# A change to a kernel

A Trainium2 kernel in raw Bass. Each change is traced through the code before it is run; then its result is given, and at the end why.

## The inputs

From the reference program:

~~~python
kernel_name = 'mk_xattn_seq_d4_seqx_r8_53e653'
~~~

The reference program's inputs, by name, type and shape:

~~~text
x: float32 [32, 64, 256]
ctx_2048: float32 [32, 64, 256]
mask_Bx1xSxS2_ff0: float32 [32, 1, 64, 64]
mask_BxS2_ik0: int32 [32, 64]
L0_xattn_Wn: float32 [64, 64]
L0_xattn_bn: float32 [64]
L0_xattn_Wm: float32 [64, 64]
L0_xattn_bm: float32 [64]
L0_xattn_Wl: float32 [64, 64]
L0_xattn_bl: float32 [64]
L0_xattn_Wo: float32 [64, 64]
L0_xattn_bo: float32 [64]
L1_xattn_ln1_scale: float32 [256]
L1_xattn_ln1_offset: float32 [256]
L1_xattn_wq1: float32 [256, 2048]
L1_xattn_bq1: float32 [2048]
L1_xattn_wk1: float32 [256, 2048]
L1_xattn_bk1: float32 [2048]
L1_xattn_wv1: float32 [256, 2048]
L1_xattn_bv1: float32 [2048]
L1_xattn_wo1: float32 [2048, 256]
L1_xattn_bo1: float32 [256]
L1_xattn_bias_k1: float32 [1, 1, 16, 128]
L1_xattn_bias_v1: float32 [1, 1, 16, 128]
L1_xattn_ln2_scale: float32 [256]
L1_xattn_ln2_offset: float32 [256]
L1_xattn_wq2: float32 [256, 2048]
L1_xattn_bq2: float32 [2048]
L1_xattn_wk2: float32 [256, 2048]
L1_xattn_bk2: float32 [2048]
L1_xattn_wv2: float32 [256, 2048]
L1_xattn_bv2: float32 [2048]
L1_xattn_wo2: float32 [2048, 256]
L1_xattn_bo2: float32 [256]
L1_xattn_bias_k2: float32 [1, 1, 16, 128]
L1_xattn_bias_v2: float32 [1, 1, 16, 128]
L1_xattn_ln_mlp_scale: float32 [256]
L1_xattn_ln_mlp_offset: float32 [256]
L1_xattn_w_fc1: float32 [256, 1024]
L1_xattn_b_fc1: float32 [1024]
L1_xattn_w_fc2: float32 [1024, 256]
L1_xattn_b_fc2: float32 [256]
L2_xattn_Wq: float32 [256, 256]
L2_xattn_bq: float32 [256]
L2_xattn_Wk: float32 [256, 64]
L2_xattn_bk: float32 [64]
L2_xattn_Wv: float32 [256, 64]
L2_xattn_bv: float32 [64]
L2_xattn_Wo: float32 [256, 256]
L2_xattn_bo: float32 [256]
L2_xattn_gamma: float32 [256]
L2_xattn_beta: float32 [256]
L3_xattn_q_w: float32 [256, 256]
L3_xattn_q_b: float32 [256]
L3_xattn_kv_w: float32 [256, 512]
L3_xattn_kv_b: float32 [512]
L3_xattn_out_w: float32 [256, 256]
L3_xattn_out_b: float32 [256]
L3_xattn_postnorm_w: float32 [256]
L3_xattn_mlp_w1: float32 [256, 1024]
L3_xattn_mlp_b1: float32 [1024]
L3_xattn_mlp_w2: float32 [1024, 256]
L3_xattn_mlp_b2: float32 [256]
~~~

## The kernel

This version passes the check below. Parts that the changes do not touch are left out, as marked.

~~~python
import concourse.bass as bass
from concourse import mybir
from contextlib import ExitStack
import numpy as np
F32 = mybir.dt.float32
F32R = mybir.dt.float32r
I32 = mybir.dt.int32
ALU = mybir.AluOpType
ACT = mybir.ActivationFunctionType
X_AXIS = mybir.AxisListType.X
B, T, D = 32, 64, 256
P = 128
PAIRS = B * T // P
KT = D // P
TOK = B * T
BLK = 512
NBLK = TOK // BLK
PPB = BLK // P
H1, K1 = 16, 128
HG = 4
# ... lines 21 to 23 left out
BANK, PSUM_BANKS = 512, 8
ds = bass.ds
class Mem:
    def __init__(self, nc, tag, psum=None):
        self.nc, self.tag, self.psum, self.stack, self.banks, self.sems = nc, tag, psum, ExitStack(), 0, []
# ... lines 29 to 38 left out
    def sb(self, name, shape, dt=F32):
        return self.stack.enter_context(self.nc.sbuf_tensor(f"{self.tag}_{name}", shape, dt))
    def ps(self, name, shape=(P, 512)):
        size, at = int(np.prod(shape[1:])), self.banks * BANK
        self.banks += -(-size // BANK)
        assert self.banks <= PSUM_BANKS, name
        view = self.psum[0:shape[0], at:at + size]
        dims = " ".join(f"d{n}" for n in range(len(shape) - 1))
        sizes = {f"d{n}": s for n, s in enumerate(shape[1:])}
        return view.rearrange(f"p ({dims}) -> p {dims}", **sizes) if len(shape) > 2 else view
    def sem(self, name):
        self.sems.append(self.stack.enter_context(self.nc.semaphore(f"{self.tag}_{name}")))
        return self.sems[-1]
# ... lines 52 to 58 left out
def load(nc, sp, loads, arrived):
    if not loads:
        return
    with nc.allow_non_contiguous_dma(reason="biases of interleaved keys and values: 512 words"):
        for dst, src in loads:
            sp.dma_start(dst, src).then_inc(arrived, 16)
    sp.wait_ge(arrived, 16 * len(loads))
# ... lines 66 to 73 left out
        rows = m.sb("rows", [5 * H1, 2, P])
# ... lines 75 to 77 left out
        cols_ps = m.ps("cols_ps", (P, 2, 5 * H1))
# ... lines 79 to 86 left out
        rows_in, cols_psum = m.sem("rows_in"), m.sem("cols_psum")
# ... lines 88 to 111 left out
            def _(pool):
                pool.memset(G.ident[:, :], 0.0).then_inc(ident_zero, 1)
                pool.wait_ge(ident_zero, 1)
                pool.affine_select(out=G.ident[:, :], in_=G.ident[:, :], compare_op=ALU.not_equal, fill=1.0,
                                   base=0, pattern=[[-1, P]], channel_multiplier=1).then_inc(ident_made, 1)
                pool.memset(G.minus_half[:, :], -0.5).then_inc(half_made, 1)
                pool.wait_ge(half_made, 1)
                for t in range(2):
                    for half in range(2):
                        ps = slice(half * PAIRS // 2, (half + 1) * PAIRS // 2)
                        pool.wait_ge(mv_done[t], ps.stop)
                        pool.tensor_scalar(rstd[t][:, ps], mv[t][:, ps, 1], 1e-5, None, ALU.add).then_inc(eps_added[t], 1)
                        pool.wait_ge(eps_added[t], half + 1)
                        pool.tensor_tensor(rstd[t][:, ps], rstd[t][:, ps], G.minus_half[:, 0:PAIRS // 2], ALU.pow).then_inc(rstd_done[t], 1)
# ... lines 126 to 147 left out
            def _(act):
                for p in range(PAIRS):
                    act.wait_ge(transposed, p + 1)
                    act.activation(G.ctx_hi[:, :, p * P:(p + 1) * P], ctx_psum[p % 3][:, :, :], ACT.Copy).then_inc(hi_done, 1)
                act.wait_ge(shift_done, 1)
                for p in range(PAIRS):
                    act.activation(G.xn[:, PAIRS + p, :], G.ctx_tok[:, p, :], ACT.Identity,
                                   bias=shift[:, p:p + 1], scale=rstd[0][:, p:p + 1])
# ... lines 156 to 203 left out
        s_ps = [m.ps(f"s_ps{i}", (P, 2, D)) for i in range(2)]
        t_ps = [m.ps(f"t_ps{i}", (P, 2, D)) for i in range(2)]
        o_ps = m.ps("o_ps", (P, D))
        c_fixed, mix_psum, mix_done, s_psum = (m.sem(n) for n in ("c_fixed", "mix_psum", "mix_done", "s_psum"))
        max_done, exp_done, rsum_done, prob_done = (m.sem(n) for n in ("max_done", "exp_done", "rsum_done", "prob_done"))
        t_psum, t_act, t_dve = (m.sem(n) for n in ("t_psum", "t_act", "t_dve"))
        y_psum, y_done, o_psum, x_done = (m.sem(n) for n in ("y_psum", "y_done", "o_psum", "x_done"))
# ... lines 211 to 213 left out
            def _(pool):
                def body(j, front, back):
                    for q in range(2):
                        if front:
                            u = 2 * j + q
                            if back:
                                pool.wait_ge(y_psum, u - 1)
                            pool.tensor_copy(c_fix[q][:, :], G.ctx_tok[:, ds(u, 1), :]).then_inc(c_fixed, 1)
                body(0, True, False)
                with pool.Fori(1, STEPS) as j:
                    body(j, True, True)
# ... lines 225 to 335 left out
def phase_features(nc, G, tag, src, dst_hi, dst_lo, kind, eps=0.0, scale=None, offset=None,
                   update=False, mlp=None, loads=(), have_stats=True,
                   attention=None):
# ... lines 339 to 355 left out
        arrived = m.sem("arrived")
        if attention:
            i_att, wo_dram, bo_dram = attention
            wo, bo = m.sb("wo", [P, H1, D]), m.sb("bo", [1, D])
# ... lines 360 to 494 left out
                def normalize(b):
                    dve.wait_ge(rstd_done, b + 1)
                    dve.wait_ge(mv_done, PPB * (b + 1))
                    for p in range(PPB * b, PPB * (b + 1)):
                        if kind == "ln":
                            dve.tensor_scalar(normed[:, p, :], src[:, p, :], mv[:, p, 0:1], rstd[:, p:p + 1],
                                              ALU.subtract, ALU.mult).then_inc(normed_done, 1)
                        else:
                            dve.tensor_scalar(normed[:, p, :], src[:, p, :], rstd[:, p:p + 1], None,
                                              ALU.mult).then_inc(normed_done, 1)
# ... lines 505 to 530 left out
class Operands:
    pass
# ... lines 533 to 539 left out
    w.loads = [(w.stage_qk[:, h, n, :, :], w.qk_dram[n][:, :, h * K1:(h + 1) * K1]) for h in range(2) for n in range(2)] + \
              [(w.stage_vo[:, :].rearrange("p (k n) -> p k n", k=KT), w.v_dram[:, :, 0:HG * K1])]
    return w
def phase_layer1_attention(nc, A, G, i, w):
    NI = NG * NBLK
    KP = T + 1
    CHUNKS = HG * PPB
    GROUPS = ((0, 6), (6, 12), (12, 16))
# ... lines 548 to 551 left out
        k_sb = m.sb("k_sb", [P, HG, 2 * PPB, KP])
        v_sb = m.sb("v_sb", [P, PPB, HG * K1])
        pt = m.sb("pt", [P, HG, 2, 2, 2, T])
# ... lines 555 to 560 left out
        rmax, rsum, rinv = (m.sb(n, [P, CHUNKS]) for n in ("rmax", "rsum", "rinv"))
        bp_t = m.sb("bp_t", [P, 2, 2, 2, T])
        q_ps, k_ps = m.ps("q_ps"), m.ps("k_ps")
        s_ps = [m.ps(f"s_ps{n}", (P, b - a, KP)) for n, (a, b) in enumerate(GROUPS)]
        t_ps = [m.ps(f"t_ps{n}", (P, 2, 2, P)) for n in range(2)]
        o_full = m.ps("o_ps")
        v_ps = [q_ps, k_ps]
        flat = [t[:, :, :, :].rearrange("p h a n -> p (h a n)") for t in t_ps]
        c_ps = [q_ps, k_ps, flat[0], flat[1]]
        o_ps = [o_full[:, 0:D], flat[1][:, 0:D]]
# ... lines 571 to 575 left out
        q_psum, k_psum, v_psum, s_psum, t_psum, c_psum, o_psum, bt_psum = (m.sem(n) for n in
            ("q_psum", "k_psum", "v_psum", "s_psum", "t_psum", "c_psum", "o_psum", "bt_psum"))
# ... lines 578 to 580 left out
        max_done, shifted, exp_done, sum_done, inv_done, prob_ready = (m.sem(n) for n in
            ("max_done", "shifted", "exp_done", "sum_done", "inv_done", "prob_ready"))
# ... lines 583 to 587 left out
            def _(sp):
                for g in range(NG):
                    for h in range(2 if g == 0 else 0, HG):
                        sp.wait_ge(wqk_ready, HG * g + h - 1)
                        for n in range(2):
                            head = HG * g + h
                            sp.dma_start(stage_qk[:, h % 2, n, :, :],
                                         w.qk_dram[n][:, :, head * K1:(head + 1) * K1]).then_inc(qk_in[h % 2], 16)
                    if g:
                        sp.wait_ge(wo_ready, g)
                        sp.dma_start(stage_vo[:, :].rearrange("p (k n) -> p k n", k=KT),
                                     w.v_dram[:, :, HG * K1 * g:HG * K1 * (g + 1)]).then_inc(vo_in, 16)
                    sp.wait_ge(wv_ready, g + 1)
                    sp.dma_start(stage_vo[:, :].rearrange("p (h n) -> p h n", h=HG),
                                 w.o_dram[:, HG * g:HG * (g + 1), :]).then_inc(vo_in, 16)
# ... lines 603 to 705 left out
                def context(j):
                    for copied in v_ready:
                        pe.wait_ge(copied, 2 * j + 2)
                    pe.wait_ge(q_ready, HG * min(j + 2, NI))
                    pe.wait_ge(k_ready, HG * min(j + 2, NI))
                    for h in range(HG):
                        pe.wait_ge(pt_ready, 4 * j + 2 * (h // 2) + 2 if h < 2 else 4 * j + 4)
                        for p in range(PPB):
                            mm = pe.matmul(c_ps[h][:, p * P:(p + 1) * P], v_sb[:, p, h * K1:(h + 1) * K1],
                                           pt[:, h, p // 2, p % 2, :, :].rearrange("p u t -> p (u t)"), start=True, stop=True)
                        mm.then_inc(c_psum, 1)
# ... lines 717 to 756 left out
                def exponent(j, group):
                    a, b = GROUPS[group]
                    act.wait_ge(shifted, len(GROUPS) * j + group + 1)
                    act.activation(soft[:, a:b, :], soft[:, a:b, :], ACT.Exp, scale=q_scale).then_inc(exp_done, 1)
# ... lines 761 to 817 left out
                def normalize(j, group):
                    a, b = GROUPS[group]
                    done = len(GROUPS) * j + group + 1
                    dve.wait_ge(exp_done, done)
                    dve.tensor_reduce(rsum[:, a:b], soft[:, a:b, :], X_AXIS, ALU.add).then_inc(sum_done, 1)
                    dve.wait_ge(sum_done, done)
                    dve.reciprocal(rinv[:, a:b], rsum[:, a:b]).then_inc(inv_done, 1)
                    dve.wait_ge(inv_done, done)
                    if j:
                        dve.wait_ge(t_psum, 2 * j)
                    dve.tensor_tensor(prob[:, a:b, :], soft[:, a:b, 0:T],
                                      rinv[:, a:b].unsqueeze(2).to_broadcast([P, b - a, T]), ALU.mult).then_inc(prob_ready, 1)
# ... lines 830 to 840 left out
                def add_output(j, p):
                    pair = PPB * (j % NBLK) + p
                    dve.wait_ge(o_psum, PPB * j + p + 1)
                    dve.tensor_tensor(G.x_res[:, pair, :], o_ps[p % 2], G.x_res[:, pair, :], ALU.add).then_inc(x_added, 1)
                    if last_group(j):
                        dve.wait_ge(x_added, PPB * j + p + 1)
                        dve.bn_stats(G.stats[:, pair, :], G.x_res[:, pair, :])
# ... lines 848 to 873 left out
    w.w_loads = [(w.w1[:, :, :], w1_dram.rearrange("(k p) n -> p k n", p=P)),
                 (w.w2[:, :, :], w2_dram.rearrange("(f p) n -> p f n", p=P))]
    w.small_loads = [(w.b1_rows[:, :], b1_dram.rearrange("(f p) -> f p", p=P)),
                     (w.b2[:, :], b2_dram.rearrange("(o n) -> o n", o=1).partition_broadcast(P))]
# ... lines 878 to 885 left out
def phase_mlp(nc, G, tag, feat_hi, feat_lo, w, func, join_context=False, loads=()):
# ... lines 887 to 895 left out
        arrived, b1_psum, b1_done, b2_added = (m.sem(n) for n in ("arrived", "b1_psum", "b1_done", "b2_added"))
        hid_psum, raw_done, hi_done, act_ready, out_psum, x_done = (m.sem(n) for n in
            ("hid_psum", "raw_done", "hi_done", "act_ready", "out_psum", "x_done"))
        with nc.Block() as block:
            @block.sync
            def _(sp):
                load(nc, sp, loads, arrived)
            @block.gpsimd
            def _(pool):
                for p in range(PAIRS):
                    pool.tensor_tensor(G.x_res[:, p, :], G.x_res[:, p, :], w.b2[:, :], ALU.add).then_inc(b2_added, 1)
                if join_context:
                    for k in range(KT):
                        for q in range(NBLK):
                            whole, hi, lo = (t[:, k, q * BLK:(q + 1) * BLK] for t in (G.ctx_f, G.ctx_hi, G.ctx_lo))
                            pool.tensor_tensor(whole, hi.bitcast(F32), lo.bitcast(F32), ALU.add)
# ... lines 912 to 949 left out
            def _(act):
                act.wait_ge(b1_psum, 1)
                act.activation(b1[:, :], hid_ps[0][:, 0:FT], ACT.Copy).then_inc(b1_done, 1)
                act.wait_ge(b1_done, 1)
                def block_of_tokens(j, first):
                    for f in range(FT):
                        n = FT * j + f
                        act.wait_ge(hid_psum, n + 1)
                        if not first or f >= 2:
                            act.wait_ge(act_ready, n - 1)
                        act.activation(act_raw[f % 2][:, :], hid_ps[f % RING][:, :], func, bias=b1[:, f:f + 1]).then_inc(raw_done, 1)
                block_of_tokens(0, True)
                with act.Fori(1, NBLK) as j:
                    block_of_tokens(j, False)
# ... lines 964 to 986 left out
MAKE_V, SCORE, EXP, NORMALIZE, TURN, VALUES, OUTPUT, ADD = 3, 2, 3, 4, 5, 6, 7, 7
# ... lines 988 to 993 left out
def narrow_operands(m, A, layer):
    two = layer == 2
    w = Operands()
    w.wq = m.sb(f"wq{layer}", [P, KT, D])
    w.wkv = m.sb(f"wkv{layer}", [P, KT, 2, 64] if two else [P, KT, 2 * D])
    w.wo = m.sb(f"wo{layer}", [P, KT, D])
    w.rows = m.sb(f"rows{layer}", [4 if two else 6, P])
    w.o_bias = m.sb(f"o_bias{layer}", [P, D])
    if not two:
        w.mask = m.sb(f"mask{layer}", [P, B * T], I32)
# ... lines 1004 to 1006 left out
        w.loads = [(w.rows[c:c + 1, 64 * g:64 * g + 64].rearrange("o (v d) -> o v d", d=8), q_bias[c:c + 1, g]) for c in range(2) for g in range(2)] + \
# ... lines 1008 to 1013 left out
        bias = name("bo")
    else:
        name = lambda n: A[f"L3_xattn_{n}"]
        kv_bias = name("kv_b").rearrange("(c p w) -> w c p", c=2, w=2)
        w.loads = [(w.rows[0:2, :], name("q_b").rearrange("(c p) -> c p", p=P)),
                   (w.rows[2:4, :], kv_bias[0]), (w.rows[4:6, :], kv_bias[1]),
                   (w.wq[:, :, :], name("q_w").rearrange("(k p) n -> p k n", p=P)),
                   (w.wkv[:, :, :], name("kv_w").rearrange("(k p) n -> p k n", p=P)),
                   (w.wo[:, :, :], name("out_w").rearrange("(k p) n -> p k n", p=P)),
                   (w.mask[:, :], A["mask_BxS2_ik0"].rearrange("(o b) t -> o (b t)", o=1).partition_broadcast(P))]
        bias = name("out_b")
    w.loads.append((w.o_bias[:, :], bias.rearrange("(o n) -> o n", o=1).partition_broadcast(P)))
    return w
def phase_narrow_attention(nc, A, G, layer, w, dst, loads=()):
    two = layer == 2
    GR, NK = (8, 64) if two else (4, 128)
    HD = 8 if two else 16
# ... lines 1031 to 1034 left out
    with Mem(nc, f"l{layer}", G.psum) as m:
        kv_cols = 64 if two else D
        BV = 3 if two else 4
        KC = P if two else D
        wq = m.sb("wq", [P, KT, D]) if two else w.wq
        wk = m.sb("wk", [P, KT, KC])
        wv = m.sb("wv", [P, KT, kv_cols])
        wo = w.wo
        cols = m.sb("cols", [P, 8])
        mask = m.sb("mask", [P, B, NK])
        spread = m.sb("spread", [P, 8])
        odd_even = m.sb("odd_even", [P, 2])
        q_bd = [m.sb(f"q_bd{n}", [P, 2, 2, P] if two else [P, 2, 2, 8 * T]) for n in range(2)]
# ... lines 1048 to 1052 left out
        pt = [m.sb(f"pt{n}", [P, 4, P]) for n in range(2)]
        ot = m.sb("ot", [P, 2, P])
        even_part = m.sb("even_part", [P, T])
        rmax, rsum, rinv = ([m.sb(f"{n}{r}", [P, GR]) for r in range(2)] for n in ("rmax", "rsum", "rinv"))
        s_ps = [m.ps(f"s_ps{n}") for n in range(2)]
        t_ps, c_ps, o_ps = m.ps("t_ps"), m.ps("c_ps", (P, P)), m.ps("o_ps", (P, D))
        q_ps = m.ps("q_ps", (P, 2, P))
        k_ps = m.ps("k_ps", (P, P) if two else (P, 2, 2, P))
        v_ps = m.ps("v_ps", (P, 1 if two else 2, kv_cols))
        mask_in, arrived, spread_made, q_zero, v_zero, bias_added = (m.sem(n) for n in
            ("mask_in", "arrived", "spread_made", "q_zero", "v_zero", "bias_added"))
        w_ready, cols_psum, cols_done, mask_done = (m.sem(n) for n in
            ("w_ready", "cols_psum", "cols_done", "mask_done"))
        vx_ready, q_psum, k_psum, v_psum, q_done, k_done, v_done = (m.sem(n) for n in
            ("vx_ready", "q_psum", "k_psum", "v_psum", "q_done", "k_done", "v_done"))
        s_psum, masked, max_done, shifted, exp_done, sum_done, inv_done, prob_ready = (m.sem(n) for n in
            ("s_psum", "masked", "max_done", "shifted", "exp_done", "sum_done", "inv_done", "prob_ready"))
        t_psum, pt_done, c_psum, even_done, ot_done, o_psum, x_done = (m.sem(n) for n in
# ... lines 1071 to 1074 left out
        with nc.Block() as block:
            @block.sync
            def _(sp):
                if two:
                    for g in range(2):
                        sp.dma_start(mask[64 * g:64 * g + 64, :, :],
                                     A["mask_Bx1xSxS2_ff0"].rearrange("b o q t -> q (b o) t")).then_inc(mask_in, 16)
                load(nc, sp, loads, arrived)
            @block.gpsimd
            def _(pool):
                pool.memset(spread[:, :], 1.0).then_inc(spread_made, 1)
                n = 1
                for base in (0, 64) if two else (0,):
                    for cm, b0, pat in ((1, -base, -HD), (-1, base + HD - 1, HD)):
                        pool.wait_ge(spread_made, n)
                        rows_ = slice(base, base + (64 if two else P))
                        pool.affine_select(out=spread[rows_, :], in_=spread[rows_, :], compare_op=ALU.is_ge, fill=0.0,
                                           base=b0 + cm * base, pattern=[[pat, 8]], channel_multiplier=cm).then_inc(spread_made, 1)
# ... lines 1093 to 1096 left out
                def body(j, front, back):
                    for i, at in unit_slots(j, front, back):
# ... lines 1099 to 1109 left out
                        if i == 1 and at(0):
                            pair = at(0)[0]
# ... lines 1112 to 1115 left out
            def _(pe):
# ... lines 1117 to 1120 left out
                def accumulate(out, products):
                    for n, (a, b) in enumerate(products):
                        mm = pe.matmul(out, a, b, start=(n == 0), stop=(n == len(products) - 1))
                    return mm
                def body(j, front, back):
                    for i, at in unit_slots(j, front, back):
# ... lines 1127 to 1134 left out
                        if at(SCORE):
                            pair, t, par = at(SCORE)
# ... lines 1137 to 1148 left out
                        if i == 0 and at(0):
                            pair = at(0)[0]
                            x_new, ctx = (t[:, :, ds(pair * P, P)] for t in (G.feat_f, G.ctx_f))
# ... lines 1152 to 1164 left out
                        if i == MAKE_V and at(MAKE_V):
                            pair = at(MAKE_V)[0]
# ... lines 1167 to 1171 left out
                            mm.then_inc(v_psum, 1)
                        if at(OUTPUT) and at(OUTPUT)[1] == UNITS - 1:
                            pair = at(OUTPUT)[0]
                            pe.wait_ge(ot_done, UNITS * (pair + 1))
                            pe.wait_ge(x_done, pair + 1)
                            accumulate(o_ps[:, :], [(ot[:, c, :], wo[:, c, :]) for c in range(KT)]).then_inc(o_psum, 1)
                        if at(VALUES):
                            pair, t, par = at(VALUES)
                            n, b, c = UNITS * pair + t, t // 2, t % 2
                            pe.wait_ge(pt_done, n + 1)
                            pe.wait_ge(v_done, pair + 1)
                            wait(pe, ot_done, n)
                            v = v_bd[par][:, b, :] if two else v_bd[par][:, b, c, :]
                            accumulate(c_ps[0:VR, :], [(v[:, VR * q:VR * (q + 1)], pt[t % 2][:, q, :]) for q in range(4)]).then_inc(c_psum, 1)
                skewed(pe, STEPS, body)
            @block.scalar
            def _(act):
                act.wait_ge(cols_psum, 1)
                n_rows = w.rows.shape[0]
                act.activation(cols[:, 0:n_rows], c_ps[:, 0:n_rows], ACT.Copy).then_inc(cols_done, 1)
                act.wait_ge(cols_done, 1)
# ... lines 1193 to 1196 left out
                def body(j, front, back):
                    for i, at in unit_slots(j, front, back):
                        if at(EXP):
                            act.wait_ge(shifted, number(at(EXP)) + 1)
                            tile = soft[at(EXP)[1]]
                            act.activation(tile[:, :, :], tile[:, :, :], ACT.Exp).then_inc(exp_done, 1)
                        if at(TURN):
                            act.wait_ge(t_psum, number(at(TURN)) + 1)
                            act.activation(pt[at(TURN)[1] % 2][:, :, :].rearrange("p q n -> p (q n)"), t_ps[:, :], ACT.Copy).then_inc(pt_done, 1)
                        prep, half = (at(0)[0], at(0)[2]) if at(0) else (None, None)
                        if prep is not None and i == 0 and two:
                            act.wait_ge(q_psum, prep + 1)
                            for c in range(2):
# ... lines 1210 to 1212 left out
                                a.then_inc(q_done, 1)
                        if prep is not None and i == 0 and not two:
                            act.wait_ge(k_psum, prep + 1)
# ... lines 1216 to 1218 left out
                            a.then_inc(k_done, 1)
                        if prep is not None and i == MAKE_V:
                            act.wait_ge(v_psum, prep + 1)
# ... lines 1222 to 1231 left out
                            a.then_inc(v_done, 1)
                        if at(VALUES):
                            n, b, c = number(at(VALUES)), at(VALUES)[1] // 2, at(VALUES)[1] % 2
                            act.wait_ge(c_psum, n + 1)
                            if two:
# ... lines 1237 to 1239 left out
                                a.then_inc(ot_done, 1)
                            else:
                                act.activation(even_part[:, :], c_ps[:, 0:T], ACT.Identity, bias=cols[:, BV + c:BV + c + 1],
                                               scale=odd_even[:, 0:1]).then_inc(even_done, 1)
                skewed(act, STEPS, body)
            @block.vector
            def _(dve):
                if two:
                    for n in range(2):
                        dve.memset(q_bd[n][:, :, :, :], 0.0).then_inc(q_zero, 1)
                for k in range(KT):
                    if two:
                        keys = w.wkv[:, k, 0, :].unsqueeze(1).to_broadcast([P, 2, 64])
# ... lines 1253 to 1256 left out
                    else:
                        kv = w.wkv[:, k, :].rearrange("p (c w) -> p w c", w=2)
                        values = kv[:, 1, :]
                        dve.tensor_copy(wk[:, k, :], kv[:, 0, :])
                    copied = dve.tensor_copy(wv[:, k, :], values)
                copied.then_inc(w_ready, 1)
                dve.memset(rmax[0][:, :], 0.0).then_inc(x_done, 1)
                dve.wait_ge(x_done, 1)
                if not two:
                    dve.wait_ge(spread_made, 3)
                    dve.tensor_reduce(odd_even[:, :], spread[:, :].rearrange("p (h e) -> p e h", e=2), X_AXIS, ALU.add).then_inc(mask_done, 1)
# ... lines 1268 to 1270 left out
                else:
                    dve.tensor_scalar(mask[:, :, 0:T], w.mask[:, :].rearrange("p (b t) -> p b t", b=B), 0, dropped,
                                      ALU.is_equal, ALU.mult).then_inc(mask_done, 1)
                    dve.wait_ge(mask_done, 2)
                dve.wait_ge(spread_made, 5 if two else 3)
                dve.wait_ge(cols_done, 1)
                def make_vx(prep):
                    wait(dve, v_psum, prep)
                    for k in range(KT):
                        for s, src in enumerate((G.ctx_f,) if two else (G.ctx_f, G.feat_f)):
                            tokens = src[:, k, ds(prep * P, P)]
# ... lines 1282 to 1286 left out
                def add_output(pair):
                    dve.wait_ge(o_psum, pair + 1)
                    dve.wait_ge(bias_added, pair + 1)
                    x = dst[:, ds(pair, 1), :]
                    dve.tensor_tensor(x, o_ps[:, :], x, ALU.add).then_inc(x_done, 1)
                def body(j, front, back):
                    for i, at in unit_slots(j, front, back):
                        prep, half = (at(0)[0], at(0)[2]) if at(0) else (None, None)
                        if at(NORMALIZE):
                            n, t = number(at(NORMALIZE)), at(NORMALIZE)[1]
                            dve.wait_ge(exp_done, n + 1)
                            dve.tensor_reduce(rsum[t % 2][:, :], soft[t][:, :, :], X_AXIS, ALU.add).then_inc(sum_done, 1)
                            dve.wait_ge(sum_done, n + 1)
                            wait(dve, prob_ready, n - 1)
                            dve.reciprocal(rinv[t % 2][:, :], rsum[t % 2][:, :]).then_inc(inv_done, 1)
                        if prep is not None and i == 2:
                            make_vx(prep)
                        if at(SCORE):
                            pair, t, _ = at(SCORE)
                            n, b = UNITS * pair + t, t // 2
                            s3 = s_ps[t % 2][:, :].rearrange("p (g t) -> p g t", g=GR)
                            dve.wait_ge(s_psum, n + 1)
                            wait(dve, prob_ready, n - 3)
                            dve.scalar_tensor_tensor(soft[t][:, :, :], s3, score_scale,
                                                     mask[:, ds(2 * pair + b, 1), :].to_broadcast([P, GR, NK]),
                                                     ALU.mult, ALU.add).then_inc(masked, 1)
                            dve.wait_ge(masked, n + 1)
                            wait(dve, shifted, n - 1)
                            dve.tensor_reduce(rmax[t % 2][:, :], soft[t][:, :, :], X_AXIS, ALU.max).then_inc(max_done, 1)
                        if prep is not None and i == 0 and two:
                            dve.wait_ge(k_psum, prep + 1)
                            dve.scalar_tensor_tensor(k_bd[half][:, :, :], k_ps[:, :].unsqueeze(1).to_broadcast([P, 8, P]),
                                                     cols[:, 2:3], spread[:, :].unsqueeze(2).to_broadcast([P, 8, P]),
                                                     ALU.add, ALU.mult).then_inc(k_done, 1)
                        if prep is not None and i < 2 and not two:
                            c = i
                            dve.wait_ge(q_psum, prep + 1)
                            for b in range(2):
                                q = dve.scalar_tensor_tensor(
                                    q_bd[half][:, c, b, :].rearrange("p (h t) -> p h t", h=8),
                                    q_ps[:, c, b * T:(b + 1) * T].unsqueeze(1).to_broadcast([P, 8, T]),
                                    cols[:, c:c + 1], spread[:, :].unsqueeze(2).to_broadcast([P, 8, T]),
                                    ALU.add, ALU.mult)
                            q.then_inc(q_done, 1)
                        if at(ADD) and at(ADD)[1] == UNITS - 1:
                            add_output(at(ADD)[0])
                        if at(VALUES) and not two:
                            n, b, c = number(at(VALUES)), at(VALUES)[1] // 2, at(VALUES)[1] % 2
                            dve.wait_ge(even_done, n + 1)
# ... lines 1336 to 1341 stand in the diff
    G = Global()
    with Mem(nc, "g") as m:
        G.psum = m.stack.enter_context(nc.psum_tensor("psum", [P, PSUM_BANKS * BANK], F32))
        G.x_res = m.sb("x_res", [P, PAIRS, D])
        G.ident = m.sb("ident", [P, P])
        G.minus_half = m.sb("minus_half", [P, 2 * PAIRS])
        G.stats = m.sb("stats", [P, PAIRS, 6])
        G.ctx_f = m.sb("ctx_f", [P, KT, TOK])
        layer2 = narrow_operands(m, A, 2)
        with Mem(nc, "split") as ms:
            G.ctx_hi = ms.sb("ctx_hi", [P, KT, TOK], F32R)
            G.ctx_lo = ms.sb("ctx_lo", [P, KT, TOK], F32R)
            G.cols = ms.sb("cols", [P, 2, 5 * H1])
            G.bvo = ms.sb("bvo", [P, D])
            with Mem(nc, "c") as mc:
                G.ctx_tok = mc.sb("ctx_tok", [P, PAIRS, D])
                G.w_t = mc.sb("w_t", [P, 4, P])
                G.bias0 = mc.sb("bias0", [P, 4])
                G.obias = mc.sb("obias", [P, 1])
                G.xn = mc.sb("xn", [P, 2 * PAIRS, D])
                phase_setup(nc, A, G)
                phase_layer0(nc, A, G)
            G.bias_prob = ms.sb("bias_prob", [P, PAIRS, H1 + 1])
            feat = [ms.sb(n, [P, KT, TOK], F32R) for n in ("feat_hi", "feat_lo")]
            G.feat_hi, G.feat_lo = feat
            for i in (1, 2):
                with Mem(nc, f"w{i}") as mw:
                    w = attention_operands(mw, A, i)
                    phase_features(nc, G, f"ln{i}", G.x_res, *feat, "ln", 1e-5,
                                   A[f"L1_xattn_ln{i}_scale"], A[f"L1_xattn_ln{i}_offset"], loads=w.loads,
                                   attention=(i, A[f"L1_xattn_wo{i}"], A[f"L1_xattn_bo{i}"]))
                    phase_layer1_attention(nc, A, G, i, w)
            with Mem(nc, "m1") as mm:
                mlp = mlp_operands(mm, *(A[f"L1_xattn_{n}"] for n in ("w_fc1", "b_fc1", "w_fc2", "b_fc2")))
                mlp = mlp_split(mm, mlp, loaded=False)
                phase_features(nc, G, "ln3", G.x_res, *feat, "ln", 1e-5,
                               A["L1_xattn_ln_mlp_scale"], A["L1_xattn_ln_mlp_offset"], mlp=mlp)
                phase_mlp(nc, G, "mlp1", *feat, mlp, ACT.Gelu, join_context=True, loads=layer2.loads)
        attn_out = m.sb("attn_out", [P, PAIRS, D])
# ... lines 1381 to 1392 stand in the diff
            phase_features(nc, G, "rms", attn_out, *feat, "rms", 1e-6, A["L3_xattn_postnorm_w"], mlp=mlp, have_stats=False)
            phase_mlp(nc, G, "mlp3", *feat, mlp, ACT.Gelu_apprx_tanh)
        phase_store(nc, G.x_res, out)
def phase_store(nc, src, out):
    with Mem(nc, "st") as m:
        stored = m.sem("stored")
        with nc.Block() as block:
            @block.sync
            def _(sp):
                sp.dma_start(out.rearrange("(p b) t d -> (b t) p d", b=2), src[:, :, :]).then_inc(stored, 16)
                sp.wait_ge(stored, 16)
def kernel(**inputs):
    import numpy as _np
    import concourse.bacc as _bacc
    from concourse import mybir as _mybir
    from concourse.bass_utils import run_bass_kernel_spmd as _run
    nc = _bacc.Bacc("TRN2", target_bir_lowering=False, num_devices=1)
    arrays, args = {}, {}
    for name, value in inputs.items():
        a = _np.ascontiguousarray(value)
        arrays[f"in_{name}"] = a
        args[name] = nc.dram_tensor(f"in_{name}", a.shape, _mybir.dt.from_np(a.dtype), kind="ExternalInput").ap()
    out = nc.dram_tensor("out_0", (B, T, D), F32, kind="ExternalOutput").ap()
    build(nc, args, out)
    r = _run(nc, [arrays], core_ids=[0])
    return r.results[0]["out_0"]
~~~

## The check

Each version is built for the chip and then run in the instruction-level simulator with its race detector on. The run must end, and the outputs must be finite and agree with the reference within bounds. A version can fail by a data race, a semaphore race, a deadlock, NaN or inf, wrong values, a read of memory that it has not written, or a refusal by the build. The simulator fills memory that was never written with NaN and refuses most reads of bytes that still belong to an earlier tile. The race detector takes semaphore waits and drains, with what follows from them, as order. Queue order serves between TensorE's matmuls and transposes, except in the row-tile case below; on another engine it does not order a compute instruction's write after an earlier compute instruction's read, whatever the distance. It also counts as data races, when nothing orders them, two engines on one PSUM bank and 32-partition quadrant, reads included; two matmuls from different row tiles of one tiling mode into one bank and quadrant; and two Pool instructions in which different Q7 cores both read or both write the same 16 partitions, the cores being counted from each operand's start partition. A wait on an engine's compute instruction covers its earlier compute instructions. Most reads of SBUF or PSUM bytes last written under another tensor's name are refused, padding included.

## Change 1, to the kernel above

~~~diff
--- before.py
+++ after.py
@@ -1336,6 +1336,315 @@
                             dve.scalar_tensor_tensor(ot[:, c, b * T:(b + 1) * T], c_ps[:, T:2 * T], odd_even[:, 1:2],
                                                      even_part[:, :], ALU.mult, ALU.add).then_inc(ot_done, 1)
                 skewed(dve, STEPS, body)
+def latent_operands(m, A):
+    name = lambda n: A[f"L3_xattn_{n}"]
+    w = Operands()
+    w.wq, w.wkv, w.wo = m.sb("wq3", [P, KT, D]), m.sb("wkv3", [P, KT, 2 * D]), m.sb("wo3", [P, KT, D])
+    w.rows, w.o_bias = m.sb("rows3", [6, P]), m.sb("o_bias3", [P, D])
+    w.mask, w.mask_t = m.sb("mask3", [P, TOK], I32), m.sb("mask_t3", [T, B], I32)
+    kv_bias = name("kv_b").rearrange("(c p w) -> w c p", c=2, w=2)
+    mask = A["mask_BxS2_ik0"]
+    w.loads = [(w.rows[0:2, :], name("q_b").rearrange("(c p) -> c p", p=P)),
+               (w.rows[2:4, :], kv_bias[0]), (w.rows[4:6, :], kv_bias[1]),
+               (w.wq[:, :, :], name("q_w").rearrange("(k p) n -> p k n", p=P)),
+               (w.wkv[:, :, :], name("kv_w").rearrange("(k p) n -> p k n", p=P)),
+               (w.wo[:, :, :], name("out_w").rearrange("(k p) n -> p k n", p=P)),
+               (w.mask[:, :], mask.rearrange("(o b) t -> o (b t)", o=1).partition_broadcast(P)),
+               (w.mask_t[:, :], mask.rearrange("b t -> t b")),
+               (w.o_bias[:, :], name("out_b").rearrange("(o n) -> o n", o=1).partition_broadcast(P))]
+    return w
+def phase_latent_attention(nc, A, G, w, dst, loads=()):
+    NH, HD = 16, 16
+    TILES, ROWS = 4, 32
+    with Mem(nc, "l3", G.psum) as m:
+        wk, wv = m.sb("wk", [P, KT, D]), m.sb("wv", [P, KT, D])
+        cols, bv_wide = m.sb("cols", [P, 6]), m.sb("bv_wide", [P, KT, P])
+        masked, keep = m.sb("masked", [P, TOK]), m.sb("keep", [P, B])
+        spread, own, diag = m.sb("spread", [P, 8]), m.sb("own", [P, 2]), m.sb("diag", [P, 4])
+        pick = m.sb("pick", [P, P], F32R)
+        gap = m.sb("gap", [P, KT, P])
+        q_bd, k_sb = m.sb("q_bd", [P, 2, 2, 2, 2, T]), m.sb("k_sb", [P, 2, 2, 2, 2, T])
+        v_one = m.sb("v_one", [P, 2, 2, NH, HD + 1])
+        rmax, lift = m.sb("rmax", [P, TILES, ROWS]), m.sb("lift", [P, 4, P], F32R)
+        pt = m.sb("pt", [P, TILES, 2, 2, 2, T])
+        rinv, ctx_n, ot = m.sb("rinv", [P, NH]), m.sb("ctx_n", [P, NH, HD]), m.sb("ot", [P, 2, P])
+        s_ps = m.ps("s_ps", (P, TILES, 2, 2, P))
+        k_ps, v_ps, c_bank, q_bank = m.ps("k_ps", (P, 2, 2, P)), m.ps("v_ps", (P, 2, D)), m.ps("c_bank"), m.ps("q_bank")
+        c_ps = c_bank[:, 0:NH * (HD + 1)].rearrange("p (h d) -> p h d", h=NH)
+        ct_ps = c_bank[:, 0:D].rearrange("p (c n) -> p c n", c=2)
+        q_ps = q_bank[:, 0:D].rearrange("p (c n) -> p c n", c=2)
+        mt_ps, cols_ps, bias_ps = q_bank[:, D:D + P], q_bank[:, 0:6], c_bank[:, 0:D]
+        o_ps = k_ps[:, 0, :, :].rearrange("p s n -> p (s n)")
+        arrived, spread_made, own_made, diag_made, pick_made, rmax_zero = (m.sem(n) for n in
+            ("arrived", "spread_made", "own_made", "diag_made", "pick_made", "rmax_zero"))
+        w_ready, cols_psum, cols_done, bv_done, bias_psum, bias_done, masked_done, keep_done = (m.sem(n) for n in
+            ("w_ready", "cols_psum", "cols_done", "bv_done", "bias_psum", "bias_done", "masked_done", "keep_done"))
+        gap_step, chosen, ones_done, bias_added = (m.sem(n) for n in ("gap_step", "chosen", "ones_done", "bias_added"))
+        q_psum, k_psum, v_psum, q_done, k_done, v_done = (m.sem(n) for n in
+            ("q_psum", "k_psum", "v_psum", "q_done", "k_done", "v_done"))
+        a_psum, max_done, mt_psum, lift_done, b_psum, exp_done = (m.sem(n) for n in
+            ("a_psum", "max_done", "mt_psum", "lift_done", "b_psum", "exp_done"))
+        c_psum, inv_done, norm_done, ct_psum, ot_done, o_psum, x_done = (m.sem(n) for n in
+            ("c_psum", "inv_done", "norm_done", "ct_psum", "ot_done", "o_psum", "x_done"))
+        def there(pair):
+            return 0 <= pair < PAIRS
+        def batch(b):
+            return slice(T * b, T * b + T)
+        with nc.Block() as block:
+            @block.sync
+            def _(sp):
+                load(nc, sp, loads, arrived)
+            @block.gpsimd
+            def _(pool):
+                pool.memset(spread[:, :], 1.0).then_inc(spread_made, 1)
+                for n, (cm, b0, pat) in enumerate(((1, 0, -HD), (-1, HD - 1, HD))):
+                    pool.wait_ge(spread_made, n + 1)
+                    pool.affine_select(out=spread[:, :], in_=spread[:, :], compare_op=ALU.is_ge, fill=0.0,
+                                       base=b0, pattern=[[pat, 8]], channel_multiplier=cm).then_inc(spread_made, 1)
+                def choose(p):
+                    cols_ = slice(p * P, (p + 1) * P)
+                    ctx, x_new = G.ctx_f[:, :, cols_], G.feat_f[:, :, cols_]
+                    pool.tensor_tensor(gap[:, :, :], x_new, ctx, ALU.subtract).then_inc(gap_step, 1)
+                    pool.wait_ge(gap_step, 2 * p + 1)
+                    pool.tensor_tensor(gap[:, :, :], gap[:, :, :], masked[:, cols_].unsqueeze(1).to_broadcast([P, KT, P]),
+                                       ALU.mult).then_inc(gap_step, 1)
+                    pool.wait_ge(gap_step, 2 * p + 2)
+                    pool.tensor_tensor(ctx, ctx, gap[:, :, :], ALU.add).then_inc(chosen, 1)
+                    pool.wait_ge(chosen, p + 1)
+                def weigh(p):
+                    if p >= 2:
+                        pool.wait_ge(c_psum, p - 1)
+                    pool.tensor_copy(v_one[:, p % 2, :, :, HD:HD + 1], keep[:, 2 * p:2 * p + 2].unsqueeze(2).unsqueeze(3)
+                                     .to_broadcast([P, 2, NH, 1])).then_inc(ones_done, 1)
+                def residual(p):
+                    pool.tensor_tensor(dst[:, p, :], G.x_res[:, p, :], w.o_bias[:, :], ALU.add).then_inc(bias_added, 1)
+                pool.wait_ge(masked_done, 1)
+                choose(0)
+                choose(1)
+                pool.wait_ge(keep_done, 2)
+                pool.wait_ge(bias_done, 1)
+                for t in range(PAIRS):
+                    weigh(t)
+                    if there(t + 2):
+                        choose(t + 2)
+                    residual(t)
+            @block.tensor
+            def _(pe):
+                def accumulate(out, products):
+                    for n, (a, b) in enumerate(products):
+                        mm = pe.matmul(out, a, b, start=(n == 0), stop=(n == len(products) - 1))
+                    return mm
+                def keys(p):
+                    pe.wait_ge(chosen, p + 1)
+                    if p:
+                        pe.wait_ge(k_done, 2 * p)
+                    if p >= 4:
+                        pe.wait_ge(x_done, p - 3)
+                    for c in range(2):
+                        for s, tokens in enumerate((G.ctx_f, G.feat_f)):
+                            mm = accumulate(k_ps[:, c, s, :], [(wk[:, k, c * P:(c + 1) * P], tokens[:, k, p * P:(p + 1) * P])
+                                                               for k in range(KT)])
+                        mm.then_inc(k_psum, 1)
+                def queries(p):
+                    if p:
+                        pe.wait_ge(q_done, 2 * p)
+                    if p >= 2:
+                        pe.wait_ge(lift_done, p - 1)
+                    for c in range(2):
+                        mm = accumulate(q_ps[:, c, :], [(w.wq[:, k, c * P:(c + 1) * P], G.feat_f[:, k, p * P:(p + 1) * P])
+                                                        for k in range(KT)])
+                    mm.then_inc(q_psum, 1)
+                def own_rows(side, p, c, i, b):
+                    return side[ROWS * i:ROWS * (i + 1), p % 2, c, b, :, :].rearrange("p s t -> p (s t)")
+                def scores(p):
+                    pe.wait_ge(q_done, 2 * p + 2)
+                    pe.wait_ge(k_done, 2 * p + 2)
+                    if p:
+                        pe.wait_ge(exp_done, 2 * p)
+                    for b in range(2):
+                        for c in range(2):
+                            for i in range(TILES):
+                                mm = pe.matmul(s_ps[:, i, b, c, :], own_rows(q_bd, p, c, i, b),
+                                               own_rows(k_sb, p, c, i, b), start=True, stop=True)
+                    mm.then_inc(a_psum, 1)
+                def turn_max(p):
+                    pe.wait_ge(max_done, 2 * p + 2)
+                    pe.wait_ge(q_done, 2 * min(p + 2, PAIRS))
+                    pe.transpose(mt_ps, rmax[:, :, :].rearrange("p i r -> p (i r)"), G.ident[:, :]).then_inc(mt_psum, 1)
+                def turned_scores(p):
+                    pe.wait_ge(lift_done, p + 1)
+                    for i in range(TILES):
+                        rows = slice(ROWS * i, ROWS * (i + 1))
+                        pe.matmul(s_ps[:, i, :, :, :].rearrange("p b c n -> p (b c n)"), pick[rows, :],
+                                  lift[rows, :, :].rearrange("p s n -> p (s n)"), start=True, stop=False)
+                    for b in range(2):
+                        for c in range(2):
+                            for i in range(TILES):
+                                mm = pe.matmul(s_ps[:, i, b, c, :], own_rows(k_sb, p, c, i, b),
+                                               own_rows(q_bd, p, c, i, b), start=False, stop=True)
+                    mm.then_inc(b_psum, 1)
+                def values_in(p):
+                    if p:
+                        pe.wait_ge(v_done, 2 * p)
+                    for b in range(2):
+                        for k in range(KT):
+                            for s, tokens in enumerate((G.ctx_f, G.feat_f)):
+                                mm = pe.matmul(v_ps[T * s:T * s + T, b, :], tokens[:, k, p * P + T * b:p * P + T * b + T],
+                                               wv[:, k, :], start=(k == 0), stop=(k == KT - 1))
+                    mm.then_inc(v_psum, 1)
+                def context(p):
+                    pe.wait_ge(exp_done, 2 * p + 2)
+                    pe.wait_ge(v_done, 2 * p + 2)
+                    pe.wait_ge(ones_done, p + 1)
+                    if p:
+                        pe.wait_ge(ot_done, p)
+                    for h in range(NH):
+                        c, i, h2 = h // 8, h % 8 // 2, h % 2
+                        for b in range(2):
+                            mm = pe.matmul(c_ps[batch(b), h, :], pt[:, i, b, c, h2, :], v_one[:, p % 2, b, h, :], start=True, stop=True)
+                    mm.then_inc(c_psum, 1)
+                def turn_context(p):
+                    pe.wait_ge(norm_done, p + 1)
+                    for c in range(2):
+                        mm = pe.transpose(ct_ps[:, c, :], ctx_n[:, 8 * c:8 * c + 8, :].rearrange("p h d -> p (h d)"), G.ident[:, :])
+                    mm.then_inc(ct_psum, 1)
+                def outputs(p):
+                    pe.wait_ge(ot_done, p + 1)
+                    pe.wait_ge(k_done, 2 * min(p + 4, PAIRS))
+                    accumulate(o_ps, [(ot[:, c, :], w.wo[:, c, :]) for c in range(KT)]).then_inc(o_psum, 1)
+                pe.transpose(cols_ps, w.rows[:, :], G.ident[0:6, 0:6]).then_inc(cols_psum, 1)
+                pe.wait_ge(bv_done, 1)
+                accumulate(bias_ps, [(bv_wide[:, c, :], w.wo[:, c, :]) for c in range(KT)]).then_inc(bias_psum, 1)
+                pe.wait_ge(w_ready, 1)
+                pe.wait_ge(cols_done, 1)
+                pe.wait_ge(pick_made, 1)
+                keys(0)
+                queries(0)
+                pe.wait_ge(bias_done, 1)
+                for t in range(PAIRS + 3):
+                    if there(t - 1):
+                        scores(t - 1)
+                        values_in(t - 1)
+                    if there(t - 2):
+                        context(t - 2)
+                    if there(t - 1):
+                        turn_max(t - 1)
+                    if there(t - 3):
+                        outputs(t - 3)
+                    if there(t - 1):
+                        turned_scores(t - 1)
+                    if there(t + 1):
+                        keys(t + 1)
+                        queries(t + 1)
+                    if there(t - 2):
+                        turn_context(t - 2)
+            @block.scalar
+            def _(act):
+                def move_keys(p):
+                    for c in range(2):
+                        act.wait_ge(k_psum, 2 * p + c + 1)
+                        act.activation(k_sb[:, p % 2, c, :, :, :].rearrange("p b s t -> p s b t"),
+                                       k_ps[:, c, :, :].rearrange("p s (b t) -> p s b t", b=2), ACT.Identity, bias=cols[:, 2 + c:3 + c]).then_inc(k_done, 1)
+                def move_values(p):
+                    act.wait_ge(v_psum, p + 1)
+                    if p >= 2:
+                        act.wait_ge(c_psum, p - 1)
+                    for b in range(2):
+                        act.activation(v_one[:, p % 2, b, :, 0:HD], v_ps[:, b, :].rearrange("p (h d) -> p h d", h=NH), ACT.Copy,
+                                       scale=keep[:, 2 * p + b:2 * p + b + 1]).then_inc(v_done, 1)
+                def exponent(p):
+                    act.wait_ge(b_psum, p + 1)
+                    for n in (0, 2):
+                        act.activation(pt[:, n:n + 2, :, :, :, :].rearrange("p i b c h t -> p (i b c h t)"),
+                                       s_ps[:, n:n + 2, :, :, :].rearrange("p i b c n -> p (i b c n)"), ACT.Exp,
+                                       scale=1.0 / HD).then_inc(exp_done, 1)
+                act.wait_ge(cols_done, 1)
+                act.wait_ge(keep_done, 2)
+                move_keys(0)
+                for t in range(PAIRS + 1):
+                    if there(t - 1):
+                        move_values(t - 1)
+                        exponent(t - 1)
+                    if there(t + 1):
+                        move_keys(t + 1)
+            @block.vector
+            def _(dve):
+                def maxima(p):
+                    dve.wait_ge(a_psum, p + 1)
+                    for n in (0, 2):
+                        dve.tensor_reduce(rmax[:, n:n + 2, 0:4], s_ps[:, n:n + 2, :, :, :].rearrange("p i b c n -> p i (b c) n"),
+                                          X_AXIS, ALU.max, negate=True).then_inc(max_done, 1)
+                def lift_max(p):
+                    dve.wait_ge(mt_psum, p + 1)
+                    if p:
+                        dve.wait_ge(b_psum, p)
+                    dve.tensor_tensor(lift[:, :, :], mt_ps.unsqueeze(1).to_broadcast([P, 4, P]),
+                                      diag[:, :].unsqueeze(2).to_broadcast([P, 4, P]), ALU.mult).then_inc(lift_done, 1)
+                def normalize(p):
+                    dve.wait_ge(c_psum, p + 1)
+                    dve.reciprocal(rinv[:, :], c_ps[:, :, HD]).then_inc(inv_done, 1)
+                    dve.wait_ge(inv_done, p + 1)
+                    if p:
+                        dve.wait_ge(ct_psum, p)
+                    dve.tensor_tensor(ctx_n[:, :, :], c_ps[:, :, 0:HD], rinv[:, :].unsqueeze(2).to_broadcast([P, NH, HD]),
+                                      ALU.mult).then_inc(norm_done, 1)
+                def add_output(p):
+                    dve.wait_ge(o_psum, p + 1)
+                    dve.wait_ge(bias_added, p + 1)
+                    dve.tensor_tensor(dst[:, p, :], o_ps, dst[:, p, :], ALU.add).then_inc(x_done, 1)
+                def place_queries(p):
+                    dve.wait_ge(q_psum, p + 1)
+                    if p >= 2:
+                        dve.wait_ge(b_psum, p - 1)
+                    for c in range(2):
+                        for b in range(2):
+                            placed = dve.scalar_tensor_tensor(q_bd[:, p % 2, c, b, :, :], q_ps[:, c, batch(b)].unsqueeze(1).to_broadcast([P, 2, T]),
+                                                              cols[:, c:c + 1], own[:, :].unsqueeze(2).to_broadcast([P, 2, T]),
+                                                              ALU.add, ALU.mult)
+                        placed.then_inc(q_done, 1)
+                def move_context(p):
+                    dve.wait_ge(ct_psum, p + 1)
+                    if p:
+                        dve.wait_ge(o_psum, p)
+                    dve.tensor_copy(ot[:, :, :], ct_ps).then_inc(ot_done, 1)
+                dve.memset(rmax[:, :, :], 0.0).then_inc(rmax_zero, 1)
+                dve.tensor_scalar(masked[:, :], w.mask[:, :], 0, None, ALU.is_equal).then_inc(masked_done, 1)
+                dve.tensor_scalar(keep[0:T, :], w.mask_t[:, :], 0, None, ALU.not_equal).then_inc(keep_done, 1)
+                dve.memset(keep[T:P, :], 1.0).then_inc(keep_done, 1)
+                dve.wait_ge(cols_psum, 1)
+                dve.tensor_copy(cols[:, :], cols_ps).then_inc(cols_done, 1)
+                dve.wait_ge(cols_done, 1)
+                dve.tensor_copy(bv_wide[:, :, :], cols[:, 4:6].unsqueeze(2).to_broadcast([P, KT, P])).then_inc(bv_done, 1)
+                for k in range(KT):
+                    kv = w.wkv[:, k, :].rearrange("p (c w) -> p w c", w=2)
+                    dve.tensor_copy(wk[:, k, :], kv[:, 0, :])
+                    copied = dve.tensor_copy(wv[:, k, :], kv[:, 1, :])
+                copied.then_inc(w_ready, 1)
+                dve.tensor_reduce(diag[:, :], G.ident[:, :].rearrange("p (i r) -> p r i", i=TILES)[:, 0:4, :], X_AXIS, ALU.add).then_inc(diag_made, 1)
+                dve.wait_ge(diag_made, 1)
+                dve.tensor_reduce(own[:, 0:1], diag[:, :], X_AXIS, ALU.add).then_inc(own_made, 1)
+                dve.wait_ge(own_made, 1)
+                dve.tensor_copy(pick[:, :], own[:, 0:1].to_broadcast([P, P])).then_inc(pick_made, 1)
+                dve.wait_ge(pick_made, 1)
+                dve.wait_ge(spread_made, 3)
+                dve.tensor_reduce(own[:, :], spread[:, :].rearrange("p (h e) -> p e h", e=2), X_AXIS, ALU.add).then_inc(own_made, 1)
+                dve.wait_ge(own_made, 2)
+                dve.wait_ge(bias_psum, 1)
+                dve.tensor_tensor(w.o_bias[:, :], w.o_bias[:, :], bias_ps, ALU.add).then_inc(bias_done, 1)
+                dve.wait_ge(rmax_zero, 1)
+                place_queries(0)
+                for t in range(PAIRS + 3):
+                    if there(t - 1):
+                        maxima(t - 1)
+                        lift_max(t - 1)
+                    if there(t - 2):
+                        normalize(t - 2)
+                    if there(t - 3):
+                        add_output(t - 3)
+                    if there(t + 1):
+                        place_queries(t + 1)
+                    if there(t - 2):
+                        move_context(t - 2)
 class Global:
     pass
 def build(nc, A, out):
@@ -1381,12 +1690,12 @@
         mlp = mlp_operands(m, *(A[f"L3_xattn_{n}"] for n in ("mlp_w1", "mlp_b1", "mlp_w2", "mlp_b2")))
         with Mem(nc, "narrow") as mn:
             G.feat_f = mn.sb("feat_f", [P, KT, TOK])
-            layer3 = narrow_operands(mn, A, 3)
+            layer3 = latent_operands(mn, A)
             phase_features(nc, G, "ft2", G.x_res, G.feat_f, None, "plain")
             phase_narrow_attention(nc, A, G, 2, layer2, G.x_res, loads=layer3.loads)
             phase_features(nc, G, "ln4", G.x_res, G.feat_f, None, "ln", 1e-6,
                            A["L2_xattn_gamma"], A["L2_xattn_beta"], update=True, have_stats=False)
-            phase_narrow_attention(nc, A, G, 3, layer3, attn_out, loads=mlp.w_loads + mlp.small_loads)
+            phase_latent_attention(nc, A, G, layer3, attn_out, loads=mlp.w_loads + mlp.small_loads)
         with Mem(nc, "three") as mt:
             feat = [mt.sb(n, [P, KT, TOK], F32R) for n in ("feat_hi", "feat_lo")]
             mlp = mlp_split(mt, mlp, loaded=True)
~~~

### Trace

1. Hunks.
- `latent_operands`: weight tiles and loads, new `mask_t3` [64, 32] I32 by a transposing access pattern.
- `phase_latent_attention`: new SBUF tiles. PSUM: `s_ps` banks 0-3 (tile `i` in bank `i`), `k_ps` and `o_ps` bank 4, `v_ps` 5, `c_bank` 6 (`c_ps`, `ct_ps`, `bias_ps`), `q_bank` 7 (`q_ps`, `mt_ps`, `cols_ps`). Eight banks, new semaphores, five engine streams.
- `build`: both layer-3 calls are switched to the new functions.

2. Loop positions. TensorE trip t runs scores(t-1), values_in(t-1), context(t-2), turn_max(t-1), outputs(t-3), turned_scores(t-1), keys(t+1), queries(t+1), turn_context(t-2). ScalarE trip t runs move_values(t-1), exponent(t-1), move_keys(t+1). VectorE trip t runs maxima(t-1), lift_max(t-1), normalize(t-2), add_output(t-3), place_queries(t+1), move_context(t-2).

3. Is there a cycle of waits? TensorE trip 0: keys(1) needs `k_done` 2 (prologue move_keys(0)), queries(1) needs `q_done` 2. Trip 1: turn_max(0) needs `max_done` 2 and `q_done` 4 (VectorE trip 0); keys(2) needs `k_done` 4 (ScalarE trip 0). Trip 3: context(1) needs `ot_done` 1 (VectorE trip 2, after turn_context(0) of TensorE trip 2). outputs(0) needs `k_done` 8, from move_keys(3) in ScalarE trip 2, which needs only keys(3) of TensorE trip 2. keys(4) needs `x_done` 1, from add_output(0), whose outputs(0) was issued earlier in trip 3. lift_max(2) precedes it and needs turn_max(2), also earlier. The last waits are capped at 32 by `min`, and ScalarE's trip 16 runs exponent(15). Every wait is reachable.

4. Banks 0-3. scores(p) waits `exp_done` 2p; maxima waits `a_psum`; turned_scores waits `lift_done` p+1, an increment by a later VectorE instruction than maxima(p); exponent waits `b_psum`. Row tile `i` (32 rows) writes only bank `i`. Ordered throughout.

5. Bank 4. outputs(p) overwrites `k_ps[:, 0]` after `k_done` 2(p+4) covers move_keys(p+3), the last keys issued. keys(p+4) waits `x_done` p+1. Tail: outputs(12) in trip 15 follows keys(15), which waited `x_done` 12. keys(16) does not exist, so does outputs(13) in trip 16 still follow add_output(12)? It waits `ot_done` 14, from move_context(13) in VectorE trip 15, after add_output(12) in that trip; a wait on a compute instruction covers its engine's earlier compute instructions.

6. Bank 4 again, inside keys(p). `mm.then_inc(k_psum, 1)` is indented inside `for c in range(2)`, so `k_psum` rises to 2p+1 after the c=0 matmuls. move_keys has `act.wait_ge(k_psum, 2 * p + c + 1)`. For p=0, c=0, ScalarE needs only `k_psum` 1 and then reads `k_ps[:, 0, :, :]`. `k_ps` is (P, 2, 2, P), 512 words: c=0 is columns 0-255 and c=1 is columns 256-511 of the one bank 4. TensorE goes on to the four c=1 matmuls with no wait. Does anything hold ScalarE until they end? Its other waits are `cols_done` 1 and `keep_done` 2, both VectorE prologue work independent of keys. Nothing holds TensorE back either: inside keys, `k_done` is waited only at the head. The ScalarE read and the TensorE writes cover all 128 partitions of bank 4 with no order between them. The Trainium skill, "PSUM — Partial Sum Buffer", states that two engines on one bank and quadrant collide even at disjoint columns, and the check counts this as a race. For later p, move_keys(t+1) follows exponent(t-1), which waits `b_psum` t, issued before keys(t+1), so no help comes from there. The unordered pair exists in every one of the 16 pairs, first at keys(0).

7. Does an earlier fault precede it? Prologue, bank 7: the transpose into `cols_ps` is copied after `cols_psum`; queries(0) follows `cols_done`. Bank 6: `bias_ps` waits `bv_done`, is read after `bias_psum`, and TensorE waits `bias_done` before the loop. `w.rows`, masks and weights are loaded under their own names in the layer-2 phase through `loads=layer3.loads`; `load` starts them inside its non-contiguous allowance and then waits `16 * len(loads)`. `own[:, 0:1]` is read for `pick`, then rewritten after `pick_made`. The two `keep_done` increments are waited only at 2; `own_made` is waited at 1 before the second increment is issued. Pool's `gap` steps each carry a wait. The prologue shows nothing out of order.

8. Bank 7 in the loop. queries increments once after both c. turn_max(p) waits `q_done` 2(p+2), covering place_queries(p+1). queries(p) waits `lift_done` p-1, covering lift_max(p-2), the latest reader of `mt_ps`. At the tail turn_max(15) against lift_max(14) is covered by `max_done` 32. This bank is guarded as a whole, unlike bank 4.

9. Banks 5 and 6. values_in(p) waits `v_done` 2p; the two s groups write partitions 0-63 and 64-127, different quadrants, and b=0 finishes before b=1 starts, so no `start=True` clears an open group. context(p) waits `ot_done` p; turn_context waits `norm_done`; move_context waits `ct_psum`. Each handover has its wait.

10. SBUF reuse. `k_sb[p % 2]`: move_keys(t+1) overwrites what turned_scores(t-1) read, and exponent(t-1) waited `b_psum` t just before. `q_bd` has `b_psum` p-1. `pt`: exponent(p) waits `b_psum` p+1, which follows context(p-1) on TensorE. `rmax`: maxima(p) waits `a_psum` p+1, after turn_max(p-1); columns 4-31 are zeroed by the memset. `rinv`: the reciprocal for p against the read in normalize(p-1) is ordered by `c_psum` p+1, after turn_context(p-1), which waited `norm_done`. `v_one` writers both wait `c_psum` p-1. `dst` is written by residual before add_output's `bias_added` wait. All covered.

11. Accumulation in turned_scores. The `pick` by `lift` matmul opens the whole bank with `start=True`; the four following matmuls, with `start=False`, go to disjoint 128-column slices. `diag[p, r]` is 1 where p mod 32 equals r, matching the transposed `rmax` rows 32i+(b c). Masked keys get zero values and a zero weight through `keep`; the denominator keeps the 64 unmasked latent keys. The layout is consistent, and any numeric deviation would show only after step 6.

12. Legality. PSUM is touched only by TensorE, ScalarE and VectorE, each VectorE instruction with one PSUM tensor input. The two-SBUF-input instructions start at partition 0. Open points for the build are the F32R matmul on 32-row tiles, the tile at partition 96, and `ACT.Copy` with a pointer `scale`; on the latter the Trainium skill does not say more than that Copy has its own operand handling. SBUF space cannot be totalled, since the shapes in `mlp_operands` are left out. No printed rule is broken by these lines.

13. Weighing. The fault found in the printed lines is the split `k_psum` increment: ScalarE's read of `k_ps[:, 0]` is unordered against TensorE's writes of `k_ps[:, 1]` in bank 4, independent of schedule, first at keys(0) and move_keys(0). A build refusal would come earlier but rests on nothing printed. The forecast is a PSUM bank conflict reported as a data race.

Verdict before the run: it fails with a data race (chance of passing: 6 in 100).

### Result

The version failed with a data race.

~~~text
PsumBankConflict: PSUM bank conflict (core 0): Activation READ(psum) and the earlier PE WRITE(psum) both use PSUM bank 4, partitions 0-31, and nothing orders them: the earlier instruction is PE instruction #7578 and engine Activation is only synchronized with PE instructions through #7574.
Prior Instruction I-14939 :  PE Matmult out=[dt.float32@psum_set+2432:[[4096, 128], [1, 128]]] in=[dt.float32@narrow_feat_f_set+2048:[[4096, 128], [1, 128]], dt.float32@l3_wk_set+384:[[512, 128], [1, 128]]] start_tensor_calc=False stop_tensor_calc=True tile_size=(128, 128) tile_position=(0, 0)  update:S[l3_k_psum]++1
Current Instruction I-16718 : ACT Activation wait:S[l3_k_psum]>=1 out=[dt.float32@l3_k_sb_set:[[1024, 128], [64, 2], [128, 2], [1, 64]]] in=[dt.float32@psum_set+2048:[[4096, 128], [1, 256]], dt.float32@l3_cols_set+2:[[6, 128], [1, 1]], 1, 0] func=ActivationFunctionType.Identity  update:S[l3_k_done]++1
~~~

## Why change 1 failed

Another version passed the same check. Against the failing version:

~~~diff
--- before.py
+++ after.py
@@ -1444,7 +1444,7 @@
                         for s, tokens in enumerate((G.ctx_f, G.feat_f)):
                             mm = accumulate(k_ps[:, c, s, :], [(wk[:, k, c * P:(c + 1) * P], tokens[:, k, p * P:(p + 1) * P])
                                                                for k in range(KT)])
-                        mm.then_inc(k_psum, 1)
+                    mm.then_inc(k_psum, 1)
                 def queries(p):
                     if p:
                         pe.wait_ge(q_done, 2 * p)
@@ -1481,7 +1481,7 @@
                         for c in range(2):
                             for i in range(TILES):
                                 mm = pe.matmul(s_ps[:, i, b, c, :], own_rows(k_sb, p, c, i, b),
-                                               own_rows(q_bd, p, c, i, b), start=False, stop=True)
+                                               own_rows(q_bd, p, c, i, b), start=False, stop=(b + c == 2))
                     mm.then_inc(b_psum, 1)
                 def values_in(p):
                     if p:
@@ -1541,8 +1541,8 @@
             @block.scalar
             def _(act):
                 def move_keys(p):
+                    act.wait_ge(k_psum, p + 1)
                     for c in range(2):
-                        act.wait_ge(k_psum, 2 * p + c + 1)
                         act.activation(k_sb[:, p % 2, c, :, :, :].rearrange("p b s t -> p s b t"),
                                        k_ps[:, c, :, :].rearrange("p s (b t) -> p s b t", b=2), ACT.Identity, bias=cols[:, 2 + c:3 + c]).then_inc(k_done, 1)
                 def move_values(p):
~~~

`k_ps` is (P, 2, 2, P): 512 words in bank 4, offsets 2048 to 2559. In `keys`, `mm.then_inc(k_psum, 1)` sits inside `for c in range(2)`, so `k_psum` reaches 1 after the four c=0 matmuls. In `move_keys(0)`, `act.wait_ge(k_psum, 2 * p + c + 1)` passes at 1, and ScalarE reads 256 words from 2048 while TensorE continues with the four c=1 matmuls. The message agrees: I-16718 waits `l3_k_psum>=1` and is synchronized through #7574; I-14939 is #7578, four later, writing from 2432 = 2048 + 384, the c=1, s=1 slice.

The deciding rule, in the check and in the Trainium skill, "PSUM — Partial Sum Buffer", is that two engines on one bank and quadrant need an order even at disjoint columns. Message and page agree.

The repair moves the increment after both c and puts `act.wait_ge(k_psum, p + 1)` before the loop, so the read follows all eight matmuls. The next `keys` still waits `k_done` 2p, so this is a cure. The diff also changes `stop=True` to `stop=(b + c == 2)` in `turned_scores`; that line writes banks 0-3, not bank 4, and the runs shown do not tell whether the check needed it. A chip would be harmed whenever the accesses overlap (not run): that page reports a `PSUM_COLLISION` error, status 1004, with colliding reads mostly returning wrong data.

The trace in hindsight. The forecast was right, by the real cause. Step 6 decided it: the increment inside `for c in range(2)`, the wait met at 1, both halves of `k_ps` in bank 4, first at keys(0) and move_keys(0), as the message shows. Step 12 left the SBUF total unformed because shapes were left out; the run reaching the simulator settles that the build accepted the space, the F32R matmul on 32-row tiles, the tile at partition 96 and `ACT.Copy` with a pointer `scale`. The trace named no second fault. The passing version keeps the waits of steps 3 to 5 and 7 to 10, so the check accepted them.

To carry over. When a change increments a semaphore partway through filling a PSUM tile so that another engine can start reading early, compute the bank and quadrant of the part released and of the part still being written. If they coincide, and the engine still writing does not wait for the reader before it writes on, the increment belongs after the last matmul of that fill into that bank.
